# Projection evacuation: ScalarE alone reads the PSUM bank, and VectorE forms the high and low float32r halves from SBUF

A Trainium2 kernel in raw Bass, reviewed for correctness before it was run.

## The reference

~~~python
import numpy as np
import jax
import jax.numpy as jnp
def _softmax(x, axis=-1):
    return jax.nn.softmax(x, axis=axis)
def _gelu(x):
    return jax.nn.gelu(x, approximate=True)
def _silu(x):
    return jax.nn.silu(x)
def _sigmoid(x):
    return jax.nn.sigmoid(x)
def _layernorm(x, axis=-1, eps=1e-05):
    m = jnp.mean(x, axis=axis, keepdims=True)
    v = jnp.var(x, axis=axis, keepdims=True)
    return (x - m) / jnp.sqrt(v + eps)
def _scatter_add(tgt, idx, src, axis=0):
    return tgt.at[idx].add(src)
def _segment_sum(src, seg, n):
    return jax.ops.segment_sum(src, seg, n)
kernel_name = 'mk_conv_seq_d4_conv_nchw512_r2_d4b286'
def setup_inputs(seed: int=0):
    np.random.seed(seed)
    _w = jnp.asarray
    def _rec_inputs():
        import jax
        import jax.numpy as jnp
        _gk = jax.random.key(seed)
        x = -0.0005207 + 1.001 * jax.random.normal(jax.random.fold_in(_gk, 1), (1, 256, 32, 32), jnp.float32)
        return x
    x = _rec_inputs()
    def _L0_conv_setup():
        import jax, jax.numpy as jnp
        import numpy as np
        CH = 256
        HEADS = 8
        REDUCTION = 2
        INNER = max(CH // REDUCTION, HEADS)
        POS_RES = 16
        LN_EPS = 1e-05
        key = jax.random.key(seed)
        ks = jax.random.split(key, 7)
        B, H, W = (1, 32, 32)
        x = jax.random.normal(ks[0], (B, CH, H, W), dtype=jnp.float32)
        w_qkv = jax.random.normal(ks[1], (INNER * 3, CH), dtype=jnp.float32) * 0.02
        w_proj = jax.random.normal(ks[2], (CH, INNER), dtype=jnp.float32) * 0.02
        b_proj = jnp.zeros((CH,), dtype=jnp.float32)
        pos_bias = jax.random.normal(ks[3], (1, HEADS, POS_RES, POS_RES), dtype=jnp.float32) * 0.02
        gamma = jnp.ones((CH,), dtype=jnp.float32)
        beta = jnp.zeros((CH,), dtype=jnp.float32)
        return {'x': x, 'w_qkv': w_qkv, 'w_proj': w_proj, 'b_proj': b_proj, 'pos_bias': pos_bias, 'gamma': gamma, 'beta': beta}
    _L0_conv_all = _L0_conv_setup()
    _L0_conv_in = {k: v for k, v in _L0_conv_all.items() if k in ('w_qkv', 'w_proj', 'b_proj', 'pos_bias', 'gamma', 'beta')}
    del _L0_conv_all
    def _L1_conv_setup():
        import jax, jax.numpy as jnp
        import numpy as np
        import math
        HEADS = 8
        DIM_HEAD = 32
        EMB = 256
        GROUPS = 32
        EPS = 100000.0
        key = jax.random.key(seed)
        ks = jax.random.split(key, 11)
        B, D, H, W = (2, EMB, 32, 32)
        s = 1.0 / math.sqrt(EMB)
        inp = {'input': jax.random.normal(ks[0], (B, D, H, W), dtype=jnp.float32), 'gn_gamma': jnp.ones((EMB,), dtype=jnp.float32), 'gn_beta': jnp.zeros((EMB,), dtype=jnp.float32), 'wq': jax.random.normal(ks[1], (EMB, EMB), dtype=jnp.float32) * s, 'bq': jax.random.normal(ks[2], (EMB,), dtype=jnp.float32) * 0.01, 'wk': jax.random.normal(ks[3], (EMB, EMB), dtype=jnp.float32) * s, 'bk': jax.random.normal(ks[4], (EMB,), dtype=jnp.float32) * 0.01, 'wv': jax.random.normal(ks[5], (EMB, EMB), dtype=jnp.float32) * s, 'bv': jax.random.normal(ks[6], (EMB,), dtype=jnp.float32) * 0.01, 'wo': jax.random.normal(ks[7], (EMB, EMB), dtype=jnp.float32) * s, 'bo': jax.random.normal(ks[8], (EMB,), dtype=jnp.float32) * 0.01}
        return inp
    _L1_conv_all = _L1_conv_setup()
    _L1_conv_in = {k: v for k, v in _L1_conv_all.items() if k in ('gn_gamma', 'gn_beta', 'wq', 'bq', 'wk', 'bk', 'wv', 'bv', 'wo', 'bo')}
    del _L1_conv_all
    def _L2_conv_setup():
        import jax, jax.numpy as jnp
        import numpy as np
        C = 256
        NUM_HEADS = 8
        GROUPS = min(32, C // 4)
        EPS = 1e-05
        SCALE = (C // NUM_HEADS) ** (-0.5)
        def _group_norm(x, gamma, beta):
            B, Cc, H, W = x.shape
            xg = x.reshape(B, GROUPS, Cc // GROUPS, H, W)
            mean = jnp.mean(xg, axis=(2, 3, 4), keepdims=True)
            var = jnp.var(xg, axis=(2, 3, 4), keepdims=True)
            xg = (xg - mean) * jax.lax.rsqrt(var + EPS)
            x = xg.reshape(B, Cc, H, W)
            return x * gamma[None, :, None, None] + beta[None, :, None, None]
        key = jax.random.key(seed)
        ks = jax.random.split(key, 7)
        B, H, W = (8, 32, 32)
        x = jax.random.normal(ks[0], (B, C, H, W), dtype=jnp.float32)
        gamma = jnp.ones((C,), dtype=jnp.float32)
        beta = jnp.zeros((C,), dtype=jnp.float32)
        w_qkv = jax.random.normal(ks[1], (3 * C, C), dtype=jnp.float32) * C ** (-0.5)
        b_qkv = jax.random.normal(ks[2], (3 * C,), dtype=jnp.float32) * 0.01
        w_proj = jax.random.normal(ks[3], (C, C), dtype=jnp.float32) * C ** (-0.5)
        b_proj = jax.random.normal(ks[4], (C,), dtype=jnp.float32) * 0.01
        return {'x': x, 'gamma': gamma, 'beta': beta, 'w_qkv': w_qkv, 'b_qkv': b_qkv, 'w_proj': w_proj, 'b_proj': b_proj}
    _L2_conv_all = _L2_conv_setup()
    _L2_conv_in = {k: v for k, v in _L2_conv_all.items() if k in ('gamma', 'beta', 'w_qkv', 'b_qkv', 'w_proj', 'b_proj')}
    del _L2_conv_all
    def _L3_conv_setup():
        import jax, jax.numpy as jnp
        import numpy as np
        C_IN = 256
        OUT_CH = 128
        DIM = 32
        key = jax.random.key(seed)
        ks = jax.random.split(key, 11)
        b, c, h, w = (16, C_IN, 32, 32)
        def winit(k, o, i):
            s = 1.0 / np.sqrt(i)
            return jax.random.uniform(k, (o, i), jnp.float32, -s, s)
        return {'x': jax.random.normal(ks[0], (b, c, h, w), jnp.float32), 'Wq': winit(ks[1], OUT_CH, C_IN), 'bq': winit(ks[2], OUT_CH, C_IN)[:, 0], 'Wk': winit(ks[3], OUT_CH, C_IN), 'bk': winit(ks[4], OUT_CH, C_IN)[:, 0], 'Wv': winit(ks[5], C_IN, C_IN), 'bv': winit(ks[6], C_IN, C_IN)[:, 0], 'Ws': winit(ks[7], DIM, C_IN), 'bs': winit(ks[8], DIM, C_IN)[:, 0], 'We': winit(ks[9], DIM, C_IN), 'be': winit(ks[10], DIM, C_IN)[:, 0]}
    _L3_conv_all = _L3_conv_setup()
    _L3_conv_in = {k: v for k, v in _L3_conv_all.items() if k in ('Wq', 'bq', 'Wk', 'bk', 'Wv', 'bv', 'Ws', 'bs', 'We', 'be')}
    del _L3_conv_all
    return {'x': x, 'L0_conv_w_qkv': _L0_conv_in['w_qkv'], 'L0_conv_w_proj': _L0_conv_in['w_proj'], 'L0_conv_b_proj': _L0_conv_in['b_proj'], 'L0_conv_pos_bias': _L0_conv_in['pos_bias'], 'L0_conv_gamma': _L0_conv_in['gamma'], 'L0_conv_beta': _L0_conv_in['beta'], 'L1_conv_gn_gamma': _L1_conv_in['gn_gamma'], 'L1_conv_gn_beta': _L1_conv_in['gn_beta'], 'L1_conv_wq': _L1_conv_in['wq'], 'L1_conv_bq': _L1_conv_in['bq'], 'L1_conv_wk': _L1_conv_in['wk'], 'L1_conv_bk': _L1_conv_in['bk'], 'L1_conv_wv': _L1_conv_in['wv'], 'L1_conv_bv': _L1_conv_in['bv'], 'L1_conv_wo': _L1_conv_in['wo'], 'L1_conv_bo': _L1_conv_in['bo'], 'L2_conv_gamma': _L2_conv_in['gamma'], 'L2_conv_beta': _L2_conv_in['beta'], 'L2_conv_w_qkv': _L2_conv_in['w_qkv'], 'L2_conv_b_qkv': _L2_conv_in['b_qkv'], 'L2_conv_w_proj': _L2_conv_in['w_proj'], 'L2_conv_b_proj': _L2_conv_in['b_proj'], 'L3_conv_Wq': _L3_conv_in['Wq'], 'L3_conv_bq': _L3_conv_in['bq'], 'L3_conv_Wk': _L3_conv_in['Wk'], 'L3_conv_bk': _L3_conv_in['bk'], 'L3_conv_Wv': _L3_conv_in['Wv'], 'L3_conv_bv': _L3_conv_in['bv'], 'L3_conv_Ws': _L3_conv_in['Ws'], 'L3_conv_bs': _L3_conv_in['bs'], 'L3_conv_We': _L3_conv_in['We'], 'L3_conv_be': _L3_conv_in['be']}
def reference(x, L0_conv_w_qkv, L0_conv_w_proj, L0_conv_b_proj, L0_conv_pos_bias, L0_conv_gamma, L0_conv_beta, L1_conv_gn_gamma, L1_conv_gn_beta, L1_conv_wq, L1_conv_bq, L1_conv_wk, L1_conv_bk, L1_conv_wv, L1_conv_bv, L1_conv_wo, L1_conv_bo, L2_conv_gamma, L2_conv_beta, L2_conv_w_qkv, L2_conv_b_qkv, L2_conv_w_proj, L2_conv_b_proj, L3_conv_Wq, L3_conv_bq, L3_conv_Wk, L3_conv_bk, L3_conv_Wv, L3_conv_bv, L3_conv_Ws, L3_conv_bs, L3_conv_We, L3_conv_be):
    import jax
    import jax.numpy as jnp
    def _L0_conv_ref(x, w_qkv, w_proj, b_proj, pos_bias, gamma, beta):
        import jax, jax.numpy as jnp
        import numpy as np
        CH = 256
        HEADS = 8
        REDUCTION = 2
        INNER = max(CH // REDUCTION, HEADS)
        POS_RES = 16
        LN_EPS = 1e-05
        B, C, H, W = x.shape
        d_head = INNER // HEADS
        scale = jnp.float32(d_head ** (-0.5))
        qkv = jnp.einsum('oc,bchw->bohw', w_qkv, x)
        q, k, v = jnp.split(qkv, 3, axis=1)
        def heads_view(t):
            return t.reshape(B, HEADS, d_head, H * W)
        q, k, v = (heads_view(q), heads_view(k), heads_view(v))
        attn = jnp.einsum('bhdi,bhdj->bhij', q * scale, k)
        pos = jax.image.resize(pos_bias, (1, HEADS, H, W), method='bilinear')
        pos = pos.reshape(1, HEADS, H * W)
        attn = attn + pos[..., :, None] + pos[..., None, :]
        attn = jax.nn.softmax(attn, axis=-1)
        y = jnp.einsum('bhij,bhdj->bhdi', attn, v)
        y = y.reshape(B, INNER, H, W)
        y = jnp.einsum('co,bohw->bchw', w_proj, y) + b_proj[None, :, None, None]
        z = (x + y).transpose(0, 2, 3, 1)
        mu = jnp.mean(z, axis=-1, keepdims=True)
        var = jnp.var(z, axis=-1, keepdims=True)
        z = (z - mu) / jnp.sqrt(var + LN_EPS) * gamma + beta
        return z.transpose(0, 3, 1, 2)
    def _L1_conv_ref(input, gn_gamma, gn_beta, wq, bq, wk, bk, wv, bv, wo, bo):
        import jax, jax.numpy as jnp
        import numpy as np
        import math
        HEADS = 8
        DIM_HEAD = 32
        EMB = 256
        GROUPS = 32
        EPS = 100000.0
        B, D, H, W = input.shape
        S = H * W
        residual = input
        xg = input.reshape(B, GROUPS, D // GROUPS * H * W)
        mu = jnp.mean(xg, axis=-1, keepdims=True)
        var = jnp.var(xg, axis=-1, keepdims=True)
        xn = (xg - mu) / jnp.sqrt(var + EPS)
        xn = xn.reshape(B, D, H, W) * gn_gamma[:, None, None] + gn_beta[:, None, None]
        x = xn.reshape(B, D, S).transpose(0, 2, 1)
        q = (x @ wq.T + bq).reshape(B, S, HEADS, DIM_HEAD).transpose(0, 2, 1, 3)
        k = (x @ wk.T + bk).reshape(B, S, HEADS, DIM_HEAD).transpose(0, 2, 1, 3)
        v = (x @ wv.T + bv).reshape(B, S, HEADS, DIM_HEAD).transpose(0, 2, 1, 3)
        scale = 1.0 / math.sqrt(DIM_HEAD)
        scores = jnp.einsum('bhqd,bhkd->bhqk', q * scale, k)
        attn = jax.nn.softmax(scores, axis=-1)
        o = jnp.einsum('bhqk,bhkd->bhqd', attn, v)
        o = o.transpose(0, 2, 1, 3).reshape(B, S, D)
        out = o @ wo.T + bo
        out = out.transpose(0, 2, 1).reshape(B, D, H, W)
        return out + residual
    def _L2_conv_ref(x, gamma, beta, w_qkv, b_qkv, w_proj, b_proj):
        import jax, jax.numpy as jnp
        import numpy as np
        C = 256
        NUM_HEADS = 8
        GROUPS = min(32, C // 4)
        EPS = 1e-05
        SCALE = (C // NUM_HEADS) ** (-0.5)
        def _group_norm(x, gamma, beta):
            B, Cc, H, W = x.shape
            xg = x.reshape(B, GROUPS, Cc // GROUPS, H, W)
            mean = jnp.mean(xg, axis=(2, 3, 4), keepdims=True)
            var = jnp.var(xg, axis=(2, 3, 4), keepdims=True)
            xg = (xg - mean) * jax.lax.rsqrt(var + EPS)
            x = xg.reshape(B, Cc, H, W)
            return x * gamma[None, :, None, None] + beta[None, :, None, None]
        B, Cc, H, W = x.shape
        nh, hd = (NUM_HEADS, Cc // NUM_HEADS)
        HW = H * W
        h = _group_norm(x, gamma, beta)
        qkv = jnp.einsum('oc,bchw->bohw', w_qkv, h) + b_qkv[None, :, None, None]
        qkv = qkv.reshape(B, 3, nh, hd, HW)
        q, k, v = (qkv[:, 0], qkv[:, 1], qkv[:, 2])
        scores = jnp.einsum('bhcq,bhck->bhqk', q, k) * SCALE
        attn = jax.nn.softmax(scores, axis=-1)
        out = jnp.einsum('bhqk,bhck->bhcq', attn, v)
        out = out.reshape(B, Cc, H, W)
        out = jnp.einsum('oc,bchw->bohw', w_proj, out) + b_proj[None, :, None, None]
        return x + out
    def _L3_conv_ref(x, Wq, bq, Wk, bk, Wv, bv, Ws, bs, We, be):
        import jax, jax.numpy as jnp
        import numpy as np
        C_IN = 256
        OUT_CH = 128
        DIM = 32
        b, c, h, w = x.shape
        n = h * w
        xf = x.reshape(b, c, n)
        Q = jnp.einsum('oc,bcn->bon', Wq, xf) + bq[:, None]
        K = jnp.einsum('oc,bcn->bon', Wk, xf) + bk[:, None]
        gate = jax.nn.sigmoid(jnp.mean(Q * K, axis=1, keepdims=True))
        V = jnp.einsum('oc,bcn->bon', Wv, xf) + bv[:, None]
        V_dw = V * gate
        Qs = jnp.einsum('oc,bcn->bon', Ws, xf) + bs[:, None]
        Ke = jnp.einsum('oc,bcn->bon', We, xf) + be[:, None]
        energy = jnp.einsum('bcn,bdn->bcd', V_dw, Qs)
        attention = jax.nn.softmax(energy, axis=-1)
        Vout = jnp.einsum('bcd,bdn->bcn', attention, Ke)
        return x + Vout.reshape(b, c, h, w)
    def _gn(v, G=32, eps=1e-05):
        B_, C_, H_, W_ = v.shape
        g = v.reshape(B_, G, C_ // G, H_, W_)
        m = jnp.mean(g, axis=(2, 3, 4), keepdims=True)
        s = jnp.var(g, axis=(2, 3, 4), keepdims=True)
        return ((g - m) / jnp.sqrt(s + eps)).reshape(v.shape)
    def _ln_c(v, eps=1e-06):
        m = jnp.mean(v, axis=1, keepdims=True)
        s = jnp.var(v, axis=1, keepdims=True)
        return (v - m) / jnp.sqrt(s + eps)
    def _ln_t(v, eps=1e-05):
        m = jnp.mean(v, axis=-1, keepdims=True)
        s = jnp.var(v, axis=-1, keepdims=True)
        return (v - m) / jnp.sqrt(s + eps)
    def _to_tokens(v):
        B_, C_, H_, W_ = v.shape
        return v.reshape(B_, C_, H_ * W_).transpose(0, 2, 1)
    def _from_tokens(t, like):
        B_, C_, H_, W_ = like.shape
        return t.transpose(0, 2, 1).reshape(B_, C_, H_, W_)
    x = _L0_conv_ref(x, L0_conv_w_qkv, L0_conv_w_proj, L0_conv_b_proj, L0_conv_pos_bias, L0_conv_gamma, L0_conv_beta)
    x = _L1_conv_ref(x, L1_conv_gn_gamma, L1_conv_gn_beta, L1_conv_wq, L1_conv_bq, L1_conv_wk, L1_conv_bk, L1_conv_wv, L1_conv_bv, L1_conv_wo, L1_conv_bo)
    x = _L2_conv_ref(x, L2_conv_gamma, L2_conv_beta, L2_conv_w_qkv, L2_conv_b_qkv, L2_conv_w_proj, L2_conv_b_proj)
    x = _L3_conv_ref(x, L3_conv_Wq, L3_conv_bq, L3_conv_Wk, L3_conv_bk, L3_conv_Wv, L3_conv_bv, L3_conv_Ws, L3_conv_bs, L3_conv_We, L3_conv_be)
    return x
_drawn_inputs = setup_inputs
def setup_inputs(seed=0):
    import zlib
    import numpy as np
    out = dict(_drawn_inputs(seed))
    spreads = {'L0_conv_b_proj': (0.0, 0.1),
     'L0_conv_gamma': (1.0, 0.2),
     'L0_conv_beta': (0.0, 0.1),
     'L1_conv_gn_gamma': (1.0, 0.6),
     'L1_conv_gn_beta': (0.0, 0.1),
     'L2_conv_gamma': (1.0, 0.2),
     'L2_conv_beta': (0.0, 0.1)}
    factors = {'L0_conv_w_qkv': 4.852,
     'L0_conv_w_proj': 5.553,
     'L0_conv_pos_bias': 8.0,
     'L1_conv_wq': 200.0,
     'L1_conv_bq': 200.0,
     'L1_conv_wk': 200.0,
     'L1_conv_bk': 200.0,
     'L3_conv_Wq': 5.666,
     'L3_conv_bq': 8.0,
     'L3_conv_Wk': 5.355,
     'L3_conv_bk': 8.0}
    for name, (base, spread) in spreads.items():
        noise = np.random.default_rng([zlib.crc32(name.encode()), seed]).standard_normal(out[name].shape)
        drawn = base * np.exp(spread * noise) if base else spread * noise
        out[name] = jnp.asarray(drawn.astype(out[name].dtype))
    for name, factor in factors.items():
        out[name] = (out[name] * factor).astype(out[name].dtype)
    return out
~~~

## The kernel before

This version failed with a data race:

~~~text
PsumBankConflict: PSUM bank conflict (core 0): DVE READ(S) and the earlier Activation READ(S) both use PSUM bank 0, partitions 0-31, and nothing orders them: the earlier instruction is Activation instruction #3 and engine DVE is only synchronized with Activation instructions through #0. Two engines may not access one 2048-byte PSUM bank within the same 32-partition quadrant at the same time, reads included and whether or not their bytes overlap (here partitions 0-127 on Activation and 0-127 on DVE): the bank is one single-ported RAM per partition and the hardware does not arbitrate. On trn2 the NEFF runs to completion and NRT reports TRAINIUM_NC_ERROR_TYPE_PSUM_COLLISION (NRT_EXEC_COMPLETED_WITH_ERR, code 1004), a colliding read can return corrupted data and a colliding Activation or DVE write is mostly dropped; measured for every pairing of a PE write, an Activation read or write and a DVE read or write in one block, clean across quadrants and across banks. Order the two with a semaphore wait, or put them on different banks. (neuron-cc's scheduler fences such pairs, in a pass concourse does not run; Tile serializes the accesses to each PSUM bank.)
Prior Instruction I-402 : ACT Activation wait:S[proj_done]>=1 out=[dt.float32r@qH_set:[[2048, 128], [1, 512]]] in=[dt.float32@S_set:[[3072, 128], [1, 512]], 0, 0.25, 0] func=ActivationFunctionType.Identity  update:S[proj_used]++1
[cut]
~~~

Parts that the change does not touch are left out, as marked.

~~~python
from contextlib import ExitStack
import concourse.bass as bass
from concourse import mybir
F32 = mybir.dt.float32
F32R = mybir.dt.float32r
ALU = mybir.AluOpType
ACT = mybir.ActivationFunctionType
AX = mybir.AxisListType
P = 128
C = 256
KC = C // P
N = 1024
HALF = 512
NH = 8
TILES = N // P
DP = 32
LEAD = 12
LAG = 2
STEPS = NH * TILES
E_BUFS = 4
LAYERS = 3
HEAD_DIM = (16, 32, 32)
POS_ROWS = 4
SPLIT_ROWS = tuple(3 * d + (POS_ROWS if d == 16 else 0) for d in HEAD_DIM)
SHIFT_ROWS = tuple(n + 2 for n in SPLIT_ROWS)
RING = 3
REC_PARTS = 8
NORM_GROUP = 8
EPS_LN = 1e-5
EPS_GN = (None, 1e5, 1e-5)
L3_COLS = 128 + 128 + 256 + 32
L3_DIM = 32
RES = 16
W_COLS = (3 * 128 + C, 4 * C, 4 * C)
def attention_chain(nc, x, w0, w1, w2, w3, pos_bias, cols, row3, out):
    ctx = ExitStack()
    with ctx:
        def sb(name, shape, dt=F32):
            return ctx.enter_context(nc.sbuf_tensor(name, shape, dt))
        def sem(name):
            return ctx.enter_context(nc.semaphore(name))
        X = sb("X", [P, KC, N])
        XN = sb("XN", [P, KC, N])
        q_full = sb("q_full", [P, 4, HALF])
        qH = sb("qH", [P, 2, N], F32R)
        qL = sb("qL", [P, 2, N], F32R)
        kH = sb("kH", [P, 2, N], F32R)
        kL = sb("kL", [P, 2, N], F32R)
        q_stack = sb("q_stack", [P, NH, N], F32R)
        k_stack = sb("k_stack", [P, NH, N], F32R)
        V = sb("V", [P, TILES, NH * DP])
        E = sb("E", [P, E_BUFS, N])
# ... lines 53 to 57 left out
        W = [sb(f"W{l}", [P, KC, W_COLS[l]]) for l in range(LAYERS)]
        W3 = sb("W3", [P, KC, L3_COLS + L3_DIM])
        col = sb("col", [P, 40])
        max16 = sb("max16", [P, 2, 2 * TILES])
        negmax = sb("negmax", [P, 2, TILES])
# ... lines 63 to 66 left out
        chan_avg = sb("chan_avg", [P, P])
        stats = sb("stats", [P, KC, 2, 6])
        rstd8 = sb("rstd8", [P, 2, TILES])
        spare = sb("spare", [P, 2])
        mv = sb("mv", [P, KC, 2])
        gsmall = sb("gsmall", [P, 8, KC])
        qbias = sb("qbias", [P, 2])
        obias = sb("obias", [P, KC])
        eps = sb("eps", [P, 3])
        posH = sb("posH", [NH, N], F32R)
        posL = sb("posL", [NH, N], F32R)
        bias3 = sb("bias3", [P, L3_COLS])
        gate = sb("gate", [P, 4, TILES])
        energy = sb("energy", [P, 3, KC, L3_DIM])
        esum = sb("esum", [P, 3, KC])
        pos_v = E[0:NH, 1, 0:HALF].rearrange("p (y x) -> p y x", x=RES)
        pos_t = E[0:NH, 1, HALF:N].rearrange("p (y x) -> p y x", x=RES)
        one_rows = E[0:NH, 2, :]
        pos_in = E[0:NH, 3, 0:RES * RES].rearrange("p (y x) -> p y x", x=RES)
        Ke = att[0:L3_DIM, 0, :]
        attT = att[0:L3_DIM, 1, 0:C]
        pos = att[0:NH, 0, :]
        QKV3 = E[:, :, :].rearrange("p a (b n) -> p (a b) n", n=HALF)
        QS3 = V[:, :, 0:L3_DIM]
        QK3 = V[:, :, P:2 * P]
        S = ctx.enter_context(nc.psum_tensor("S", [P, 2 * RING, HALF], F32))
        B = S[:, 0:RING, :]
        A = S[:, RING:2 * RING, :]
        PV = ctx.enter_context(nc.psum_tensor("PV", [P, HALF], F32))
        M = ctx.enter_context(nc.psum_tensor("M", [P, HALF], F32))
        B_PROJ, GAM, BET = [(0, 1), (12, 13), (24, 25)], [(2, 3), (14, 15), (26, 27)], [(4, 5), (16, 17), (28, 29)]
        BQ, BK, BV = [None, (6, 7), (18, 19)], [None, (8, 9), (20, 21)], [None, (10, 11), (22, 23)]
        BE = 30
        x_in, cols_in, w_in, w_v, pos_dma, row_in, out_dma = ([sem(f"x_in{i}") for i in range(2)], sem("cols_in"),
                                                         [sem(f"w_in{l}") for l in range(4)], sem("w_v"),
                                                         sem("pos_dma"), sem("row_in"), sem("out_dma"))
        const_set, ones_set, v_zero = sem("const_set"), sem("ones_set"), sem("v_zero")
        pool_chain, dve_chain, act_chain = sem("pool_chain"), sem("dve_chain"), sem("act_chain")
        pos_ready, pos_rows = sem("pos_ready"), sem("pos_rows")
        xn_ready = sem("xn_ready")
        qbias_set = sem("qbias_set")
        proj_done, proj_used = sem("proj_done"), sem("proj_used")
        full_ready, full_late = sem("full_ready"), sem("full_late")
        split_ready = sem("split_ready")
        stack_dma = [sem(f"stack_dma{h}") for h in range(NH)]
        a_done, a_used = sem("a_done"), sem("a_used")
        negmax_ready, rows_done, rows_used = sem("negmax_ready"), sem("rows_done"), sem("rows_used")
        shift_dma = [sem(f"shift_dma{i}") for i in range(2)]
        b_done, e_ready, pv_done, pv_used = sem("b_done"), sem("e_ready"), sem("pv_done"), sem("pv_used")
        rec_ready, att_ready, att_tail = sem("rec_ready"), sem("att_ready"), sem("att_tail")
        out_done, x_ready = sem("out_done"), sem("x_ready")
        stats_in, stat_ready, stat_done = sem("stats_in"), sem("stat_ready"), sem("stat_done")
        sd_ready = sem("sd_ready")
        vb_done = sem("vb_done")
        ln_in, ln_done, sq_ready = sem("ln_in"), sem("ln_done"), sem("sq_ready")
        rstd_ready, ln_scaled, ln_out, eps_read = sem("rstd_ready"), sem("ln_scaled"), sem("ln_out"), sem("eps_read")
        t_done, t_used, qs_ready, en_done, gate_sums, max_ready = sem("t_done"), sem("t_used"), sem("qs_ready"), sem("en_done"), sem("gate_sums"), sem("max_ready")
        attn3, at_done, at_used, ke_done, ke_used, vo_done, fin_ready = (sem("attn3"), sem("at_done"), sem("at_used"),
            sem("ke_done"), sem("ke_used"), sem("vo_done"), sem("fin_ready"))
        UNITS = [[("q", 0, 0), ("q", 0, 1), ("k", 0, 0), ("k", 0, 1), ("v", 0, 4), ("v", 4, 4)]]
        for _ in range(2):
            UNITS.append([("q", 0, 0), ("q", 0, 1), ("k", 0, 0), ("k", 0, 1)] + [("v", t, 2) for t in (0, 2, 4, 6)]
                         + [("q", 1, 0), ("q", 1, 1), ("k", 1, 0), ("k", 1, 1)])
        UNIT0 = [sum(len(u) for u in UNITS[:l]) for l in range(LAYERS)]
        QK0 = [sum(sum(x[0] != "v" for x in u) for u in UNITS[:l]) for l in range(LAYERS)]
        def qk_index(l, n):
            return QK0[l] + sum(x[0] != "v" for x in UNITS[l][:n])
        LATE = [{}, {1: 8, 3: 9, 5: 10, 7: 11}, {1: 8, 3: 9, 5: 10, 7: 11}]
        STACK_DMAS = 6
        def stack_count(l):
            return 16 * STACK_DMAS * (l + 1)
        REC_LAYER = 3 * REC_PARTS + 3
        def rec_count(l, h):
            return l * REC_LAYER + (REC_PARTS * (h // 2 + 1) if h < 6 else 3 * REC_PARTS + (1 if h == 6 else 3))
        UNIT_ORDER = (0, 2, 1, 3)
        QUARTER = HALF // 2
        block = ctx.enter_context(nc.Block())
        def head_source(l, h):
            return (0, 16 * h) if l == 0 else (h // 4, DP * (h % 4))
        def load_stack(eng, l, h):
            c, p = head_source(l, h)
            rows = HEAD_DIM[l]
            for dst, src, blk in ((q_stack, qH, 0), (k_stack, kH, 0), (q_stack, qH, 1), (k_stack, kL, 1),
                                  (q_stack, qL, 2), (k_stack, kH, 2)):
                eng.dma_start(dst[rows * blk:rows * (blk + 1), h, :].bitcast(F32),
                              src[p:p + rows, c, :].bitcast(F32)).then_inc(stack_dma[h], 16)
# ... lines 153 to 197 left out
        def _(pool):
# ... lines 199 to 218 left out
            for l in range(LAYERS):
                for h in range(NH):
                    n = l * NH + h
                    r = 64 * (h % 2)
                    last = h == NH - 1
                    if last:
                        pool.wait_ge(rec_ready, rec_count(l, h) - 1)
                    else:
                        pool.wait_ge(rec_ready, rec_count(l, h))
                    if h == 0 and l:
                        pool.wait_ge(out_done, 4 * l)
                    wide = QUARTER if last else HALF
                    for half in range(2):
                        src = slice(r + DP * half, r + DP * half + DP)
                        pool.tensor_tensor(att[DP * (h % 4):DP * (h % 4) + DP, h // 4, HALF * half:HALF * half + wide],
                                           pv_sb[src, h // 2 % 2, 0:wide], rec_sb[src, 0:wide], ALU.mult).then_inc(att_ready, 1)
        @block.scalar
        def _(act):
            act.dma_start(col[:, :], cols).then_inc(cols_in, 16)
            act.dma_start(pos_in[:, :, :], pos_bias[0]).then_inc(pos_dma, 16)
            chain = [0]
            def link(ins):
                chain[0] += 1
                ins.then_inc(act_chain, 1)
                act.wait_ge(act_chain, chain[0])
            def project_out(l, n):
                kind, c, half = UNITS[l][n]
                u = UNIT0[l] + n
                act.wait_ge(proj_done, u + 1)
                if kind == "v":
                    t, tiles = c, half
                    if l == 0:
                        act.activation(V[:, t:t + tiles, :].rearrange("p t (h d) -> p t h d", d=DP)[:, :, :, 0:16],
                                       B[:, u % RING, :].rearrange("p (t h d) -> p t h d", t=tiles, d=16),
                                       ACT.Copy).then_inc(proj_used, 1)
                    else:
                        act.activation(V[:, t:t + tiles, :], B[:, u % RING, :].rearrange("p (t d) -> p t d", t=tiles),
                                       ACT.Copy).then_inc(proj_used, 1)
                    return
                i = qk_index(l, n)
                high = (qH if kind == "q" else kH)[:, c, HALF * half:HALF * (half + 1)]
                scale = float(HEAD_DIM[l]) ** -0.5 if kind == "q" else 1.0
                bias = 0.0
                if l:
                    bias = qbias[:, c:c + 1] if kind == "q" else col[:, BK[l][c]:BK[l][c] + 1]
                if n in LATE[l].values():
                    act.wait_ge(split_ready, i - 3)
                    act.activation(q_full[:, i % 4, :], B[:, u % RING, :], ACT.Identity, bias=bias,
                                   scale=scale).then_inc(full_late, 1)
                act.activation(high, B[:, u % RING, :], ACT.Identity, bias=bias, scale=scale).then_inc(proj_used, 1)
            def probabilities(l, s):
                g = l * STEPS + s
                if g >= E_BUFS:
                    act.wait_ge(pv_done, g + 1 - E_BUFS)
                for half in range(2):
                    v = 2 * g + half
                    act.wait_ge(b_done, v + 1)
                    act.activation(E[:, g % E_BUFS, HALF * half:HALF * (half + 1)], B[:, v % RING, :],
                                   ACT.Exp).then_inc(e_ready, 1)
            def pv_out(l, h):
                n = l * NH + h
                r = 64 * (h % 2)
                act.wait_ge(pv_done, TILES * (n + 1))
                if n >= 4:
                    before = (l, h - 4) if h >= 4 else (l - 1, h + NH - 4)
                    act.wait_ge(rec_ready, rec_count(*before))
                    act.wait_ge(att_ready, 2 * (n - 3))
                if l and h == 3:
                    act.wait_ge(att_tail, 2 * l)
                slot = h // 2 % 2
                act.activation(den_sb[r:r + 64, slot, :], PV[64:128, :], ACT.Copy).then_inc(pv_used, 1)
                act.activation(pv_sb[r:r + 64, slot, :], PV[0:64, :], ACT.Copy).then_inc(pv_used, 1)
            for l in range(LAYERS):
                if l == 1:
                    for i, u in enumerate(UNIT_ORDER):
                        cs = slice(HALF * (u % 2), HALF * (u % 2 + 1))
                        act.wait_ge(ln_in, i + 1)
                        act.activation(XN[:, u // 2, cs], att[:, u // 2, cs], ACT.Square).then_inc(sq_ready, 1)
                    act.wait_ge(ln_done, 3)
                    act.activation(rstd8[:, 0, :], M[:, 8:8 + TILES], ACT.Sqrt, bias=eps[:, 0:1]).then_inc(sd_ready, 1)
                    for i, u in enumerate(UNIT_ORDER):
                        c, cs = u // 2, slice(HALF * (u % 2), HALF * (u % 2 + 1))
                        act.wait_ge(ln_scaled, i + 1)
                        act.activation(X[:, c, cs], X[:, c, cs], ACT.Identity, scale=col[:, GAM[0][c]:GAM[0][c] + 1],
                                       bias=col[:, BET[0][c]:BET[0][c] + 1]).then_inc(ln_out, 1)
                if l:
                    act.wait_ge(stat_done, 2 * l)
                    act.activation(gsmall[:, 4, :], M[:, 4:6], ACT.Sqrt,
                                   bias=eps[:, l:l + 1]).then_inc(sd_ready, 1)
                    act.activation(spare[:, 1:2], eps[:, 0:1], ACT.Exp).then_inc(eps_read, 1)
                    act.wait_ge(qbias_set, l)
                for n in range(len(UNITS[l])):
# ... lines 311 to 318 left out
                if l < 2:
                    if l == 0:
                        act.wait_ge(const_set, 6)
                    else:
                        act.wait_ge(eps_read, 2)
                    act.activation(spare[:, 0:1], eps[:, 0:1], ACT.Sqrt).then_inc(eps_read, 1)
            act.wait_ge(row_in, 16)
            for c in range(2):
                act.wait_ge(ke_done, c + 1)
                act.activation(Ke[:, HALF * c:HALF * (c + 1)], S[0:L3_DIM, 2 + 3 * c, :], ACT.Identity,
                               bias=col[0:L3_DIM, BE:BE + 1]).then_inc(ke_used, 1)
            act.wait_ge(gate_sums, TILES)
            act.activation(gate[:, 1, :], gate[:, 0, :], ACT.Exp, scale=-1.0 / 128).then_inc(sd_ready, 1)
            act.wait_ge(max_ready, 1)
            for c in range(KC):
                act.activation(energy[:, 0, c, :], M[:, L3_DIM * c:L3_DIM * (c + 1)], ACT.Exp,
                               bias=esum[:, 0, c:c + 1], accum_out=esum[:, 1, c:c + 1]).then_inc(sd_ready, 1)
        @block.vector
        def _(dve):
            chain = [0]
            def link(ins):
                chain[0] += 1
                ins.then_inc(dve_chain, 1)
                dve.wait_ge(dve_chain, chain[0])
            dve.wait_ge(pos_dma, 16)
            pv_rows = pos_v[:, :, :].rearrange("p (y two) x -> p y two x", two=2)
            tmp_rows = pos_t[:, :, :].rearrange("p (y two) x -> p y two x", two=2)
            link(dve.tensor_scalar(pos_t[:, 0:RES, :], pos_in[:, :, :], 0.25, None, ALU.mult))
            link(dve.tensor_scalar(pos_t[:, RES:2 * RES, :], pos_in[:, :, :], 0.75, None, ALU.mult))
            quarter, most = pos_t[:, 0:RES, :], pos_t[:, RES:2 * RES, :]
            link(dve.tensor_tensor(pv_rows[:, 1:RES, 0, :], most[:, 1:RES, :], quarter[:, 0:RES - 1, :], ALU.add))
            link(dve.tensor_tensor(pv_rows[:, 0:RES - 1, 1, :], most[:, 0:RES - 1, :], quarter[:, 1:RES, :], ALU.add))
            link(dve.tensor_copy(pv_rows[:, 0, 0, :], pos_in[:, 0, :]))
            link(dve.tensor_copy(pv_rows[:, RES - 1, 1, :], pos_in[:, RES - 1, :]))
            pos_x = pos.rearrange("p (y x two) -> p y x two", y=2 * RES, two=2)
            link(dve.tensor_scalar(pos_t[:, :, :], pos_v[:, :, :], 0.25, None, ALU.mult))
            link(dve.scalar_tensor_tensor(out=pos_x[:, :, 1:RES, 0], in0=pos_v[:, :, 1:RES], scalar=0.75,
                                          in1=pos_t[:, :, 0:RES - 1], op0=ALU.mult, op1=ALU.add))
            link(dve.scalar_tensor_tensor(out=pos_x[:, :, 0:RES - 1, 1], in0=pos_v[:, :, 0:RES - 1], scalar=0.75,
                                          in1=pos_t[:, :, 1:RES], op0=ALU.mult, op1=ALU.add))
            link(dve.tensor_copy(pos_x[:, :, 0, 0], pos_v[:, :, 0]))
            link(dve.tensor_copy(pos_x[:, :, RES - 1, 1], pos_v[:, :, RES - 1]))
            dve.tensor_copy(posH[:, :], pos).then_inc(pos_ready, 1)
            dve.wait_ge(pos_ready, 2)
            dve.tensor_tensor(posL[:, :], pos, posH[:, :].bitcast(F32), ALU.subtract).then_inc(pos_ready, 1)
            dve.wait_ge(cols_in, 16)
            def split(l, n):
                kind, c, half = UNITS[l][n]
                i = qk_index(l, n)
                cols_ = slice(HALF * half, HALF * (half + 1))
                late = n in LATE[l].values()
                if not late:
                    dve.wait_ge(proj_done, UNIT0[l] + n + 1)
                    scale = float(HEAD_DIM[l]) ** -0.5 if kind == "q" else 1.0
                    bias = 0.0
                    if l:
                        bias = qbias[:, c:c + 1] if kind == "q" else col[:, BK[l][c]:BK[l][c] + 1]
                    dve.tensor_scalar(q_full[:, i % 4, :], B[:, (UNIT0[l] + n) % RING, :], scale, bias,
                                      ALU.mult, ALU.add).then_inc(full_ready, 1)
                    dve.wait_ge(full_ready, 4 * l + n + 1)
                dve.wait_ge(proj_used, UNIT0[l] + n + 1)
                dve.tensor_tensor((qL if kind == "q" else kL)[:, c, cols_], q_full[:, i % 4, :],
                                  (qH if kind == "q" else kH)[:, c, cols_].bitcast(F32),
                                  ALU.subtract).then_inc(split_ready, 1)
            def maxima(l, a):
                n = l * NH + a // TILES
                for half in range(2):
                    u = 2 * (l * STEPS + a) + half
                    dve.wait_ge(a_done, u + 1)
                    if a % TILES == 0 and half == 0 and n >= 2:
                        dve.wait_ge(negmax_ready, n - 1)
                    dve.tensor_reduce(max16[:, n % 2, half * TILES + a % TILES:half * TILES + a % TILES + 1],
                                      A[:, u % RING, :], AX.X, ALU.max, negate=True).then_inc(a_used, 1)
                if a % TILES == TILES - 1:
                    dve.wait_ge(a_used, 2 * (l * STEPS + a + 1))
                    if n >= 2:
                        dve.wait_ge(rows_done, n - 1)
                    dve.tensor_tensor(negmax[:, n % 2, :], max16[:, n % 2, 0:TILES],
                                      max16[:, n % 2, TILES:2 * TILES], ALU.min).then_inc(negmax_ready, 1)
            def max_rows(l, h):
                n = l * NH + h
                dve.wait_ge(rows_done, n + 1)
                if n >= 2:
                    dve.wait_ge(shift_dma[n % 2], 32 * (n // 2))
                dve.tensor_copy(mH[:, n % 2, :], M[0:TILES, 0:P]).then_inc(rows_used, 1)
                dve.wait_ge(rows_used, 2 * n + 1)
                dve.tensor_tensor(mL[:, n % 2, :], M[0:TILES, 0:P], mH[:, n % 2, :].bitcast(F32),
                                  ALU.subtract).then_inc(rows_used, 1)
            def reciprocals(l, pair, part):
                n = l * NH + 2 * pair
                if part == 0:
                    dve.wait_ge(pv_used, 2 * (n + 2))
                    dve.wait_ge(att_ready, 2 * n)
                    if l and pair == 0:
                        dve.wait_ge(att_tail, 2 * l)
                cs = slice(HALF // REC_PARTS * part, HALF // REC_PARTS * (part + 1))
                dve.reciprocal(rec_sb[:, cs], den_sb[:, pair % 2, cs]).then_inc(rec_ready, 1)
            def last_heads(l):
                n = l * NH + NH - 2
                dve.wait_ge(pv_used, 2 * (n + 1))
                dve.wait_ge(att_ready, 2 * (n - 1))
                dve.reciprocal(rec_sb[0:64, :], den_sb[0:64, 1, :]).then_inc(rec_ready, 1)
                dve.wait_ge(pv_used, 2 * (n + 2))
                dve.wait_ge(att_ready, 2 * n)
# ... lines 423 to 426 left out
                for half in range(2):
                    src = slice(64 + DP * half, 64 + DP * half + DP)
                    dve.tensor_tensor(att[P - DP:P, KC - 1, HALF * half + QUARTER:HALF * (half + 1)],
                                      pv_sb[src, 1, QUARTER:HALF], rec_sb[src, QUARTER:HALF],
                                      ALU.mult).then_inc(att_tail, 1)
            def group_norm(l):
                g = gsmall
                dve.tensor_scalar(qbias[:, :], col[:, BQ[l][0]:BQ[l][1] + 1], float(HEAD_DIM[l]) ** -0.5, None,
                                  ALU.mult).then_inc(qbias_set, 1)
                dve.wait_ge(qbias_set, l)
                dve.wait_ge(stats_in, 4 * l)
# ... lines 438 to 441 left out
                link(dve.tensor_tensor(g[:, 1, :], mv[:, :, 0], M[:, 2:4], ALU.subtract))
                link(dve.tensor_tensor(g[:, 2, :], g[:, 1, :], g[:, 1, :], ALU.mult))
                dve.tensor_tensor(g[:, 3, :], g[:, 2, :], mv[:, :, 1], ALU.add).then_inc(stat_ready, 1)
                dve.wait_ge(sd_ready, l + 1)
                link(dve.reciprocal(g[:, 5, :], g[:, 4, :]))
                link(dve.tensor_tensor(g[:, 5, :], g[:, 5, :], col[:, GAM[l][0]:GAM[l][1] + 1], ALU.mult))
                link(dve.tensor_tensor(g[:, 6, :], g[:, 5, :], M[:, 2:4], ALU.mult))
                link(dve.tensor_tensor(g[:, 6, :], col[:, BET[l][0]:BET[l][1] + 1], g[:, 6, :], ALU.subtract))
                for u in UNIT_ORDER:
                    c, cs = u // 2, slice(HALF * (u % 2), HALF * (u % 2 + 1))
                    dve.tensor_scalar(XN[:, c, cs], X[:, c, cs], g[:, 5, c:c + 1], g[:, 6, c:c + 1],
                                      ALU.mult, ALU.add).then_inc(xn_ready, 1)
            def unit_stats(u):
                dve.bn_stats(stats[:, u // 2, u % 2, :],
                             X[:, u // 2, HALF * (u % 2):HALF * (u % 2 + 1)]).then_inc(stats_in, 1)
            for l in range(LAYERS):
                if l:
                    group_norm(l)
                n_units = len(UNITS[l])
                late = set(LATE[l].values())
                for n in range(n_units):
                    if UNITS[l][n][0] != "v" and n not in late:
                        split(l, n)
                for a in range(LEAD):
                    maxima(l, a)
                    if a in LATE[l]:
                        split(l, LATE[l][a])
                    if a == TILES - 1:
                        max_rows(l, 0)
# ... lines 471 to 480 left out
                if l == 0:
                    link(dve.tensor_copy(obias[:, :], col[:, B_PROJ[0][0]:B_PROJ[0][1] + 1]))
                else:
                    dve.wait_ge(vb_done, l)
                    link(dve.tensor_tensor(obias[:, :], M[:, 0:2], col[:, B_PROJ[l][0]:B_PROJ[l][1] + 1], ALU.add))
                for i, u in enumerate(UNIT_ORDER):
                    c, half = u // 2, u % 2
                    cs = slice(HALF * half, HALF * (half + 1))
                    dve.wait_ge(out_done, 4 * l + i + 1)
                    dve.scalar_tensor_tensor(out=X[:, c, cs], in0=S[:, u, :], scalar=obias[:, c:c + 1],
                                             in1=X[:, c, cs], op0=ALU.add, op1=ALU.add).then_inc(x_ready, 1)
                    if l == 1 and i:
                        dve.wait_ge(x_ready, 4 * l + i)
# ... lines 494 to 497 left out
                if l == 0:
# ... lines 499 to 506 left out
                    for i, u in enumerate(UNIT_ORDER):
                        c, half = u // 2, u % 2
                        cs = slice(HALF * half, HALF * (half + 1))
                        dve.wait_ge(ln_done, 4 + half)
                        dve.tensor_tensor(X[:, c, cs], att[:, c, cs], B[:, half, :], ALU.mult).then_inc(ln_scaled, 1)
                        if i >= 2:
                            dve.wait_ge(ln_out, i - 1)
# ... lines 514 to 518 left out
            for t in range(TILES):
                b = t % 2
                dve.wait_ge(t_done, t + 1)
                dve.tensor_tensor(QKV3[:, t, :], B[:, b, :], bias3[:, 0:HALF], ALU.add).then_inc(dve_chain, 1)
                chain[0] += 1
                dve.tensor_tensor(QS3[:, t, :], A[:, b, 0:L3_DIM], bias3[:, HALF:L3_COLS],
                                  ALU.add).then_inc(t_used, 1)
                dve.wait_ge(dve_chain, chain[0])
                link(dve.tensor_tensor(QK3[:, t, :], QKV3[:, t, 0:P], QKV3[:, t, P:2 * P], ALU.mult))
                dve.tensor_reduce(gate[:, 0, t:t + 1], QK3[:, t, :], AX.X, ALU.add).then_inc(gate_sums, 1)
            dve.wait_ge(sd_ready, 4)
            link(dve.tensor_scalar(gate[:, 2, :], gate[:, 1, :], 1.0, None, ALU.add))
            link(dve.reciprocal(gate[:, 3, :], gate[:, 2, :]))
            for t in range(TILES):
                dve.tensor_scalar(QS3[:, t, :], QS3[:, t, :], gate[:, 3, t:t + 1], None,
                                  ALU.mult).then_inc(qs_ready, 1)
            dve.wait_ge(en_done, 1)
            dve.tensor_reduce(esum[:, 0, :], M[:, 0:KC * L3_DIM].rearrange("p (c d) -> p c d", c=KC), AX.X, ALU.max,
                              negate=True).then_inc(max_ready, 1)
            dve.wait_ge(sd_ready, 6)
            link(dve.reciprocal(esum[:, 2, :], esum[:, 1, :]))
            for c in range(KC):
                dve.tensor_scalar(energy[:, 1, c, :], energy[:, 0, c, :], esum[:, 2, c:c + 1], None,
                                  ALU.mult).then_inc(attn3, 1)
            dve.wait_ge(at_done, 1)
            dve.tensor_copy(attT[:, :], M[0:L3_DIM, 0:C]).then_inc(at_used, 1)
            for u in range(4):
                c, half = u // 2, u % 2
                cs = slice(HALF * half, HALF * (half + 1))
                dve.wait_ge(vo_done, u + 1)
                dve.tensor_tensor(XN[:, c, cs], S[:, u, :], X[:, c, cs], ALU.add).then_inc(fin_ready, 1)
        @block.tensor
        def _(pe):
            def keep_warm(n):
                for _ in range(n):
                    pe.matmul(PV[:, 0:P], ones[:, :], ones[:, :], start=True, stop=True)
            def projection(l, n, chunks=range(KC)):
                kind, c, half = UNITS[l][n]
                u = UNIT0[l] + n
                src = X if l == 0 else XN
                if n >= RING and 0 in chunks:
                    pe.wait_ge(proj_used, u - RING + 1)
                    if n < 4 + RING:
                        pe.wait_ge(full_ready, 4 * l + min(n - RING + 1, 4))
                if kind == "v":
                    t, tiles = c, half
                    wide = HALF // tiles
                    for j in range(tiles):
                        for kc in range(KC):
                            mm = pe.matmul(B[:, u % RING, wide * j:wide * (j + 1)],
                                           src[:, kc, P * (t + j):P * (t + j + 1)],
                                           W[l][:, kc, 2 * wide:3 * wide], start=(kc == 0), stop=(kc == KC - 1))
                else:
                    wide = P if l == 0 else C
                    off = (0 if kind == "q" else wide) + P * c
                    for kc in chunks:
                        mm = pe.matmul(B[:, u % RING, :], W[l][:, kc, off:off + P],
                                       src[:, kc, HALF * half:HALF * (half + 1)],
                                       start=(kc == 0), stop=(kc == KC - 1))
                if KC - 1 in chunks:
                    mm.then_inc(proj_done, 1)
            def scores_for_max(l, a, half):
                h, t = a // TILES, a % TILES
                u = 2 * (l * STEPS + a) + half
                if t == 0 and half == 0:
                    pe.wait_ge(stack_dma[h], stack_count(l))
                if u >= RING:
                    pe.wait_ge(a_used, u - RING + 1)
                pe.matmul(A[:, u % RING, :], q_stack[0:SPLIT_ROWS[l], h, P * t:P * (t + 1)],
                          k_stack[0:SPLIT_ROWS[l], h, HALF * half:HALF * (half + 1)],
                          start=True, stop=True).then_inc(a_done, 1)
            def transpose_max(l, h):
                n = l * NH + h
                pe.wait_ge(negmax_ready, n + 1)
                if n:
                    pe.wait_ge(rows_used, 2 * n)
                pe.transpose(M[0:TILES, 0:P], negmax[:, n % 2, :], ident[:, :]).then_inc(rows_done, 1)
            def scores(l, s, half):
                v = 2 * (l * STEPS + s) + half
                h, t = s // TILES, s % TILES
                if t == 0 and half == 0:
                    n = l * NH + h
                    pe.wait_ge(shift_dma[n % 2], 32 * (n // 2 + 1))
                if v >= RING:
                    pe.wait_ge(e_ready, v - RING + 1)
                pe.matmul(B[:, v % RING, :], k_stack[0:SHIFT_ROWS[l], h, P * t:P * (t + 1)],
                          q_stack[0:SHIFT_ROWS[l], h, HALF * half:HALF * (half + 1)],
                          start=True, stop=True).then_inc(b_done, 1)
            def values(l, s):
                g = l * STEPS + s
                h, t = s // TILES, s % TILES
# ... lines 610 to 622 left out
            for l in range(LAYERS):
                pe.wait_ge(w_in[l], 16)
                if l == 0:
                    pe.wait_ge(x_in[0], 16)
                else:
                    keep_warm(14)
                    pe.wait_ge(stat_ready, 3 * l - 1)
# ... lines 630 to 634 left out
                    pe.wait_ge(xn_ready, 4 * (l - 1) + 2)
                late = set(LATE[l].values())
                for n in range(len(UNITS[l])):
                    if n == 1:
                        if l:
                            pe.wait_ge(xn_ready, 4 * l)
                        else:
                            pe.wait_ge(x_in[1], 16)
                    if n == 4 and l == 0:
                        pe.wait_ge(w_v, 16)
                    if n not in late:
                        projection(l, n)
                if l == 0:
                    pe.wait_ge(pos_rows, 16 * 12)
                for a in range(LEAD):
                    for half in range(2):
                        scores_for_max(l, a, half)
                    if a + 1 in LATE[l]:
                        projection(l, LATE[l][a + 1], (0,))
                    if a in LATE[l]:
                        projection(l, LATE[l][a], (1,))
                    if a == TILES - 1:
                        transpose_max(l, 0)
                pe.wait_ge(proj_used, UNIT0[l] + len(UNITS[l]))
                for s in range(0, STEPS, 2):
                    if s >= LAG:
                        values(l, s - LAG)
                        values(l, s - LAG + 1)
                    if s % TILES == TILES - 4 and s // TILES + 1 < NH:
                        transpose_max(l, s // TILES + 1)
# ... lines 665 to 669 left out
                for s in range(STEPS - LAG, STEPS):
                    values(l, s)
                wo = (W_COLS[l] - C)
                if l:
                    for c in range(KC):
                        for kc in range(KC):
                            mm = pe.matmul(M[:, c:c + 1], W[l][:, kc, wo + P * c:wo + P * (c + 1)],
                                           col[:, BV[l][kc]:BV[l][kc] + 1], start=(kc == 0), stop=(kc == KC - 1))
                    mm.then_inc(vb_done, 1)
                pe.wait_ge(e_ready, 2 * STEPS * (l + 1))
# ... lines 680 to 745 left out
def kernel(**inputs):
# ... lines 747 to 771 left out
    args = [nc.dram_tensor(n, a.shape, mybir.dt.from_np(a.dtype), kind="ExternalInput").ap() for n, a in arrays.items()]
    out = nc.dram_tensor("out_dram", (KC, P, N), F32, kind="ExternalOutput").ap()
# ... lines 774 to 777 left out
~~~

## The change

Each query or key projection is split into a rounded float32r high part and a low remainder, so that the score matmuls keep close to fp32 accuracy. The change makes ScalarE the only reader of the projection's PSUM bank: it applies scale and bias into `q_full` in SBUF. VectorE then rounds `q_full` into `qH` or `kH` and subtracts to get the low part. Late units keep both evacuations on ScalarE, and TensorE now needs only `proj_used` before it refills a projection bank.

~~~diff
--- before.py
+++ after.py
@@ -105,9 +105,9 @@
         pos_ready, pos_rows = sem("pos_ready"), sem("pos_rows")
         xn_ready = sem("xn_ready")
         qbias_set = sem("qbias_set")
         proj_done, proj_used = sem("proj_done"), sem("proj_used")
-        full_ready, full_late = sem("full_ready"), sem("full_late")
+        high_ready, full_late = sem("high_ready"), sem("full_late")
         split_ready = sem("split_ready")
         stack_dma = [sem(f"stack_dma{h}") for h in range(NH)]
         a_done, a_used = sem("a_done"), sem("a_used")
         negmax_ready, rows_done, rows_used = sem("negmax_ready"), sem("rows_done"), sem("rows_used")
@@ -260,13 +260,17 @@
                 scale = float(HEAD_DIM[l]) ** -0.5 if kind == "q" else 1.0
                 bias = 0.0
                 if l:
                     bias = qbias[:, c:c + 1] if kind == "q" else col[:, BK[l][c]:BK[l][c] + 1]
-                if n in LATE[l].values():
+                if i >= 4:
                     act.wait_ge(split_ready, i - 3)
-                    act.activation(q_full[:, i % 4, :], B[:, u % RING, :], ACT.Identity, bias=bias,
-                                   scale=scale).then_inc(full_late, 1)
-                act.activation(high, B[:, u % RING, :], ACT.Identity, bias=bias, scale=scale).then_inc(proj_used, 1)
+                late = n in LATE[l].values()
+                first = act.activation(q_full[:, i % 4, :], B[:, u % RING, :], ACT.Identity, bias=bias, scale=scale)
+                if late:
+                    first.then_inc(full_late, 1)
+                    act.activation(high, B[:, u % RING, :], ACT.Identity, bias=bias, scale=scale).then_inc(proj_used, 1)
+                else:
+                    first.then_inc(proj_used, 1)
             def probabilities(l, s):
                 g = l * STEPS + s
                 if g >= E_BUFS:
                     act.wait_ge(pv_done, g + 1 - E_BUFS)
@@ -365,19 +369,12 @@
             def split(l, n):
                 kind, c, half = UNITS[l][n]
                 i = qk_index(l, n)
                 cols_ = slice(HALF * half, HALF * (half + 1))
-                late = n in LATE[l].values()
-                if not late:
-                    dve.wait_ge(proj_done, UNIT0[l] + n + 1)
-                    scale = float(HEAD_DIM[l]) ** -0.5 if kind == "q" else 1.0
-                    bias = 0.0
-                    if l:
-                        bias = qbias[:, c:c + 1] if kind == "q" else col[:, BK[l][c]:BK[l][c] + 1]
-                    dve.tensor_scalar(q_full[:, i % 4, :], B[:, (UNIT0[l] + n) % RING, :], scale, bias,
-                                      ALU.mult, ALU.add).then_inc(full_ready, 1)
-                    dve.wait_ge(full_ready, 4 * l + n + 1)
                 dve.wait_ge(proj_used, UNIT0[l] + n + 1)
+                if n not in LATE[l].values():
+                    dve.tensor_copy((qH if kind == "q" else kH)[:, c, cols_], q_full[:, i % 4, :]).then_inc(high_ready, 1)
+                    dve.wait_ge(high_ready, 4 * l + n + 1)
                 dve.tensor_tensor((qL if kind == "q" else kL)[:, c, cols_], q_full[:, i % 4, :],
                                   (qH if kind == "q" else kH)[:, c, cols_].bitcast(F32),
                                   ALU.subtract).then_inc(split_ready, 1)
             def maxima(l, a):
@@ -557,10 +554,8 @@
                 u = UNIT0[l] + n
                 src = X if l == 0 else XN
                 if n >= RING and 0 in chunks:
                     pe.wait_ge(proj_used, u - RING + 1)
-                    if n < 4 + RING:
-                        pe.wait_ge(full_ready, 4 * l + min(n - RING + 1, 4))
                 if kind == "v":
                     t, tiles = c, half
                     wide = HALF // tiles
                     for j in range(tiles):
~~~

## The check

The check is the build for the chip, then a run in the instruction-level simulator with its race detector on. The run must end, and the outputs must be finite and agree with the reference within bounds. The ways it can end:

A. it passes
B. a data race: two accesses to the same memory (SBUF, PSUM or DRAM) that nothing orders, a PSUM bank conflict among them
C. a semaphore race: a wait that different increments can meet, or an increment or clear that is not ordered with a wait and can change what the wait sees
D. deadlock or hang: instructions wait on each other for ever, whether the build finds the cycle, the simulator stops, or the run times out
E. NaN or inf turns up in an output or on the way
F. wrong values: finite, but they differ from the reference by more than the check allows
G. a read of memory that was never written or still holds another tile's data, or an access out of bounds
H. the build refuses the kernel: no space, an operand or instruction that the hardware rules do not allow, or a check of the builder such as low-precision accumulation
I. the chip stops the program with an error

## The review, before the run

**Projection banks B.** Previously ScalarE and VectorE both read `B[:, u % RING, :]` after `proj_done`. After the change `split` has no PSUM operand, so only ScalarE reads these banks during projection. TensorE refills under `pe.wait_ge(proj_used, u - RING + 1)`. For late units `proj_used` is raised by the second ScalarE read, so it covers both. Dropping the `full_ready` wait is sound, since it guarded a VectorE read that no longer exists. The score matmuls start only after `proj_used` reaches `UNIT0[l] + len(UNITS[l])`. The first three units of layers 1 and 2 follow `xn_ready`, which VectorE raises after its own reads of S.

**q_full, read after write.** ScalarE writes it, and VectorE waits `proj_used >= UNIT0[l] + n + 1`. Only ScalarE raises `proj_used`, once per unit. Unit numbers rise in list order, with late units 8 to 11 last, so no other unit's increment should satisfy the wait. For late units the increment sits on the following ScalarE instruction. The quoted race message counts synchronisation "through" an instruction number, so the earlier write is covered.

**q_full, slot reuse.** There are four slots, indexed by the global `i`. Layer 0 uses i = 0..3 with no wait. Layer 1 early units have i = 4..7 and wait `split_ready` 1..4, all reached in layer 0. Layer 1 late units have i = 8..11 and wait 5..8, reached by the early splits of that layer. Layer 2 repeats this with 12..19. VectorE issues its splits in the same order as `qk_index`, so `i - 3` names exactly the previous user of the slot.

**high_ready.** Each layer has four early query or key units, n = 0..3, each adding one. The wait `4 * l + n + 1` is therefore exact: 1..4, 5..8, 9..12. It orders the copy into qH or kH before the subtraction that reads it on the same engine.

**qH and kH ownership.** Early units (c = 0) are now written by VectorE and late units (c = 1) by ScalarE, so the regions do not overlap. `load_stack` reads high and low parts together. It must wait for the split, and `split_ready` comes after the VectorE copy. Overwriting in the next layer is safe because TensorE waited `stack_dma[h]` for every head before the scores, and both writers are downstream of those scores.

**qbias and col.** ScalarE waits `qbias_set` at l. VectorE rewrites qbias in the next layer only after it has waited on `proj_used` for the late units. ScalarE already read these biases for every high part.

**Deadlock.** In layer 1, ScalarE's early units need only layer 0 splits. TensorE's late projections sit between `scores_for_max` steps, which need only the early stacks. VectorE runs `maxima(l, 7)` before `split(l, 11)`, so `negmax_ready` arrives before `transpose_max`. No cycle appears.

**Numerics and operands.** Copying F32 to F32R with `tensor_copy` and then subtracting a bitcast is the pattern already used for posH/posL. The high and low parts still sum to the same `q_full`. Shapes are `[P, HALF]` on both sides.

**Other PSUM sharing.** ScalarE and VectorE both read M in the norms and in the last layer. `stat_done`, `sd_ready`, `max_ready` and `at_done` separate those reads. During attention ScalarE reads B and PV while VectorE reads A and M. In the last layer `Ke` uses banks 2 and 5, while the token loop uses banks 0, 1, 3 and 4.

**Least trusted place.** The left-out stack-loading waits deserve the least trust. If one released a qH load on `proj_used` alone, it would now race with the VectorE copy. All six loads are issued together and include qL and kL, so this is unlikely. A second PSUM conflict, hidden until now by the first, is the other residual risk.

A 0.80, B 0.09, C 0.02, D 0.03, E 0.01, F 0.02, G 0.01, H 0.02, I 0.00

Forecast: A.

## The result

The version passed the check.

## Why

The earlier run fixes the starting point. It stopped at bank 0: an Activation with `wait:S[proj_done]>=1`, writing `qH_set` with scale 0.25, against a DVE read that nothing ordered. `proj_done>=1` is unit 0 of layer 0, and 0.25 is 16 to the power -0.5. The DVE instruction itself is cut from the message. In the code before, `split` waited only for `proj_done` and then read `B[:, (UNIT0[l] + n) % RING, :]`, the bank ScalarE was evacuating. The Trainium skill's "PSUM — Partial Sum Buffer" says such a pair collides on one bank and quadrant even when both only read.

**Projection banks.** The new `split` has no PSUM operand. `q_full`, `qH`, `kH`, `qL` and `kL` are all in SBUF, so ScalarE alone reads the bank. TensorE refills under `pe.wait_ge(proj_used, u - RING + 1)`. Layer 1 starts at u = 6, so its late units are u = 14 to 17. Unit 14 waits for 12, which is the evacuation of unit 11, the last user of bank 2. The removed `full_ready` wait protected a VectorE read that is gone.

**Late units.** ScalarE reads the bank twice, and `proj_used` sits on the second read, the one that writes `high`. With the increment on `first`, VectorE could subtract a `qH` or `kH` half not yet written, and TensorE could refill during the second read (not run).

**q_full.** ScalarE writes slot `i % 4`. VectorE reads it after `dve.wait_ge(proj_used, UNIT0[l] + n + 1)`. Reuse waits `act.wait_ge(split_ready, i - 3)`: the slot's last user is i - 4, and its subtraction brings the count to i - 3. The condition is widened to `i >= 4` because ScalarE now writes early units too. For early units `act.wait_ge(qbias_set, l)` may already give that order, so the evidence does not show that the new wait is essential there.

**The copy and the subtraction.** Both run on VectorE, and the second reads what the first wrote. The skill's "VectorE: DVE Perf Modes" says the drain between two operations does not make that safe without a semaphore. The code waits `dve.wait_ge(high_ready, 4 * l + n + 1)`. Four early units per layer give 1 to 4, 5 to 8 and 9 to 12, exactly the increments made.

One index slip here would have hung. With `i + 1` the counts fit layers 0 and 1. Layer 2 starts at i = 4 + 8 = 12, so it would wait for 13 after only nine increments (not run).

**Values.** The low half is `q_full` minus the stored high half, so whichever engine rounds, the low half is taken against the value actually stored. For early units, `q_full` and the high half now come from one evaluation of scale and bias instead of one on each engine.

**Not settled.** The loop that calls `project_out` and the waits around `load_stack` are left out. The pass covers them, but their orders cannot be read here. The pass also shows that no second bank conflict was found once the first was gone. It does not show which of the other ScalarE and VectorE pairs on `M` or `S` was close to one.

## On a chip

The pass rests on the simulator's values and its race detector. Nothing shown compares VectorE's float32r rounding in `tensor_copy` on a chip with the simulated one, and nothing shown is a chip run. The skill's PSUM page says that a collision lets the run complete with status 1004 and that colliding reads mostly get wrong data; a collision the detector missed would end that way.

## The review in hindsight

The review was right. The deciding step was "After the change `split` has no PSUM operand, so only ScalarE reads these banks during projection", together with the check that `proj_used` comes from the later of the two ScalarE reads. That disposes of the reported conflict and of the removed `full_ready` wait at once.

Its counts for `split_ready` and `high_ready` hold when redone. It gave 0.09 to a race, chiefly for a second conflict hidden behind the first and for the left-out stack loads. That was fair, because a run that stops at the first conflict says little about later ones.

One point could have gone further. For slot reuse the review named the `i >= 4` wait alone and did not mention that `qbias_set` probably covers the early units already. This does not change the forecast.

## What to carry to other kernels

When two engines evacuate one PSUM bank, letting one engine read it and the other work from the SBUF copy removes the pair altogether. Then recheck three things: the release to TensorE must prove that the last remaining read is complete (here `proj_used` sits on that read), reuse of the SBUF buffer must be ordered across engines because its writer has changed engine, and a new same-engine read after write needs a semaphore wait or an explicit drain. Count that semaphore against the units that really raise it, since a global index that skips or includes other units can fit the first layers and hang a later one.
